# A change to a kernel

A Trainium2 kernel in raw Bass for eight cores. Each change is traced through the code before it is run; then its result is given, and at the end why.

## The inputs

The reference program's inputs, by name, type and shape, before any split over the cores:

~~~text
x: float32 [8, 512, 256]
ctx_1024: float32 [8, 1024, 256]
mask_BxSxS2_if1: int32 [8, 512, 1024]
L0_xattn_w_q: float32 [256, 256]
L0_xattn_b_q: float32 [256]
L0_xattn_w_k: float32 [256, 256]
L0_xattn_b_k: float32 [256]
L0_xattn_w_v: float32 [256, 256]
L0_xattn_b_v: float32 [256]
L0_xattn_w_o: float32 [256, 256]
L0_xattn_b_o: float32 [256]
L0_ffn_w_gate: float32 [704, 256]
L0_ffn_w_up: float32 [704, 256]
L0_ffn_w_down: float32 [256, 704]
~~~

## The kernel

This version passes the check below.

~~~python
import numpy as np
def build(nc, io):
    from concourse import mybir
    from contextlib import ExitStack
    f32, bf16, i32 = mybir.dt.float32, mybir.dt.bfloat16, mybir.dt.int32
    ALU, ACT, AX = mybir.AluOpType, mybir.ActivationFunctionType, mybir.AxisListType
    P = 128
    TT, D = io["x"].shape[1:]
    S = TT * P
    S2 = io["ctx"].shape[3] * 2
    H, DK = 16, 16
    KT = S2 // P
    DC = D // P
    HM = P // DK
    MT = H // HM
    PAR = 2
    GH = P // 32
    G = MT * PAR
    SETS = G * KT
    RING = 6
    NPROB = 3
    BLK = 16
    I = io["w_gate_up"].shape[1] // DC // 2
    IK = io["w_down"].shape[1] // D
    IW = [min(P, I - P * k) for k in range(IK)]
    CH = [256, 256, I - 512]
    HIDOFF = [0, 256, 512]
    GUOFF = [0, 512, 1024]
    CUT = 384
    PARTS = ((0, CUT), (CUT, I))
    EPS = 1e-5
    NEG = -1e9
    ROOM = 40.0
    SCALE = DK ** -0.5
    MAGIC = 1.5 * 2.0 ** 22
    QSTEPS = 9
    UNTIE = 1.0 - 2.0 ** -22
    WPIECE = 704
    NWP = DC * 2 * I // WPIECE
    DPIECE = IK * D // 2
    WARM = 11
    def gate_up(t):
        return [("gu", t, ch) for ch in range(len(CH))]
    def turned(t):
        return [("th", t, part) for part in range(2)]
    F_STEPS = [("op", 0), ("op", 1), ("op", 2), ("op", 3), ("tq", 0)] + gate_up(0) + [("tq", 1)] + gate_up(1) + turned(0) + \
        [("dn", 0), ("tq", 2)] + gate_up(2) + turned(1) + [("dn", 1), ("tq", 3)] + gate_up(3) + turned(2) + [("dn", 2)] + \
        turned(3) + [("dn", 3)]
    FI = {st: k for k, st in enumerate(F_STEPS)}
    GUS = [st for st in F_STEPS if st[0] == "gu"]
    BANKS = 8
    with ExitStack() as ctx:
        def sb(name, shape, dt=f32):
            return ctx.enter_context(nc.sbuf_tensor(name, shape, dt))
        def pb(name, shape, dt=f32):
            return ctx.enter_context(nc.psum_tensor(name, shape, dt))
        def sem(name):
            return ctx.enter_context(nc.semaphore(name))
        ident, ones8, ones = sb("ident", [P, P]), sb("ones8", [HM, P]), sb("ones", [P, 1])
        neghalf, warm = sb("neghalf", [P, 1]), sb("warm", [P, 512], bf16)
        primed = sb("primed", [P, 1])
        headsum, pm = sb("headsum", [P, HM], bf16), sb("pm", [P, PAR])
        bqk = sb("bqk", [P, 2 * MT])
        bv, bo = sb("bv", [P, D]), sb("bo", [P, D])
        wqT, wkT, wvT, woT = (sb(n, [P, DC, D]) for n in ("wqT", "wkT", "wvT", "woT"))
        wgu_raw, wguT = sb("wgu_raw", [P, DC * 2 * I]), sb("wguT", [P, DC, 2 * I])
        wd_raw, wdT = sb("wd_raw", [P, IK * D]), sb("wdT", [P, IK, D])
        xres, xn = sb("xres", [P, TT, D]), sb("xn", [P, TT, D])
        stat, mv, rstd = sb("stat", [P, TT, 6]), sb("mv", [P, TT, 2]), sb("rstd", [P, TT])
        xT, cT = sb("xT", [P, DC, S]), sb("cT", [P, 2, DC, 512])
        kT, qf = sb("kT", [P, MT, S2]), sb("qf", [P, MT, S])
        qz = sb("qz", [P, MT, PAR, S])
        ksq, qsq = sb("ksq", [P, MT, S2], bf16), sb("qsq", [P, MT, S], bf16)
        peak, bound, diag = sb("peak", [HM, MT, 3]), sb("bound", [HM, MT]), sb("diag", [HM, MT, HM])
        bsh = sb("bsh", [P, MT, HM])
        v_aug = sb("v_aug", [P, KT, H, DK + 1])
        prob = sb("prob", [P, NPROB, GH, S])
        oT, oden, oc = sb("oT", [P, S]), sb("oden", [P, S // 32]), sb("oc", [P, S])
        on = sb("on", [P, MT, S])
        mask_in, mins = sb("mask_in", [P, TT, S2], i32), sb("mins", [P, TT])
        flags, flagcol, flag_word = sb("flags", [P, 4]), sb("flagcol", [P, 1]), sb("flag_word", [1, 2], i32)
        g_mask, g_keep, g_prob, g_probT = (prob[:, k // 2, 2 * (k % 2):2 * (k % 2) + 2, :].rearrange("p a s -> p (a s)") for k in range(4))
        g_max, g_den = sb("g_max", [P, 2]), sb("g_den", [P, 2])
        g_v = mask_in[:, 0:2, :].rearrange("p t s -> p (t s)").bitcast(f32).rearrange("p (k e) -> p k e", k=KT)
        x2, y, xq = (sb(n, [P, TT, D]) for n in ("x2", "y", "xq"))
        hid, qm = sb("hid", [P, TT, I]), sb("qm", [P, 2, DPIECE])
        hqT, xqT = sb("hqT", [P, TT, IK, P]), sb("xqT", [P, TT, DC, P])
        stat2, mv2, negm = sb("stat2", [P, TT, 6]), sb("mv2", [P, TT, 2]), sb("negm", [P, TT])
        rstd2, rscale, rfac = sb("rstd2", [P, TT]), sb("rscale", [P, TT, 2]), sb("rfac", [P, 2])
        qsc, qrs = sb("qsc", [P, TT, (D + I) // BLK]), sb("qrs", [P, TT, (D + I) // BLK])
        wsc, wrs = (sb(n, [P, (DC * 2 * I + IK * D) // BLK]) for n in ("wsc", "wrs"))
        score = pb("score", [P, RING, S])
        o_ps, bankM = pb("o_ps", [P, S]), pb("bankM", [P, 512])
        def f_bank_of(k):
            u = k % BANKS
            return score[:, u, :] if u < RING else (o_ps, bankM)[u - RING][:]
        x_loaded = [sem(f"x_loaded{u}") for u in range(2)]
        ctx_loaded = [sem(f"ctx_loaded{u}") for u in range(2)]
        wk_loaded, wq_loaded, wv_loaded, wo_loaded, wd_loaded = (sem(f"w_{n}_loaded") for n in ("k", "q", "v", "o", "d"))
        bqk_loaded, bv_loaded, bo_loaded = (sem(f"b_{n}_loaded") for n in ("qk", "v", "o"))
        wgu_loaded = [sem(f"w_gu_loaded{u}") for u in range(2)]
        mask_loaded = [sem(f"mask_loaded{u}") for u in range(2)]
        id0, id_ready, head_cut, head_ready, neg_ready, vones_ready, o_zeroed, ones_ready, warm_ready, fac_ready = (
            sem(n) for n in ("id0", "id_ready", "head_cut", "head_ready", "neg_ready", "vones_ready", "o_zeroed",
                             "ones_ready", "warm_ready", "fac_ready"))
        mv_ready, eps_added, rstd_ready, xn_ready = (sem(n) for n in ("mv_ready", "eps_added", "rstd_ready", "xn_ready"))
        xt_filled, xt0_kept, xt1_kept = sem("xt_filled"), sem("xt0_kept"), sem("xt1_kept")
        k_filled, k_kept, k_squared = sem("k_filled"), sem("k_kept"), sem("k_squared")
        q_filled, q_kept, q_squared, qz_ready = (sem("q_" + n) for n in ("filled", "kept", "squared", "z_ready"))
        k1_filled, k1_kept, k1_squared = sem("k1_filled"), sem("k1_kept"), sem("k1_squared")
        n_filled, n_taken, diag_ready, b_filled, b_ready = (sem(n) for n in ("n_filled", "n_taken", "diag_ready", "b_filled", "b_ready"))
        v_filled, v_taken = sem("v_filled"), sem("v_taken")
        qk_done, exp_done, pv_done, o_free, o_norm = (sem(n) for n in ("qk_done", "exp_done", "pv_done", "o_free", "o_norm"))
        wgu_ready, wd_ready = sem("wgu_ready"), sem("wd_ready")
        flagcol_ready, fl_filled, flag_ready = (sem(n) for n in ("flagcol_ready", "fl_filled", "flag_ready"))
        g_loaded, g_score, g_free, g_shifted, g_exp, g_scaled, g_turned, g_copied, g_out, g_kept, dve_g = (
            sem("g_" + n) for n in ("loaded", "score", "free", "shifted", "exp", "scaled", "turned", "copied", "out", "kept", "dve"))
        f_filled, f_copied, f_taken, f_tanh, xres_ready, moments, mv2_ready, negm_ready, xc_ready = (
            sem(n) for n in ("f_filled", "f_copied", "f_taken", "f_tanh", "xres_ready", "moments", "mv2_ready", "negm_ready", "xc_ready"))
        eps2_added, rstd2_ready, rscale_ready, xq_ready, hq_ready = (
            sem(n) for n in ("eps2_added", "rstd2_ready", "rscale_ready", "xq_ready", "hq_ready"))
        y_stored, dve_chain, passed = sem("y_stored"), sem("dve_chain"), sem("passed")
        block = ctx.enter_context(nc.Block())
        def f_freed(eng, k):
            gu = F_STEPS[k][0] == "gu"
            eng.wait_ge(f_taken if gu else f_copied, sum((st[0] == "gu") == gu for st in F_STEPS[:k + 1]))
        def piece(k):
            if k < NWP:
                n, lo, raw, dst = WPIECE, k * WPIECE, wgu_raw, wguT[:].rearrange("p c n -> p (c n)")
                b = lo // BLK
            else:
                n, lo, raw, dst = DPIECE, (k - NWP) * DPIECE, wd_raw, wdT[:].rearrange("p k n -> p (k n)")
                b = (NWP * WPIECE + lo) // BLK
            return b, n // BLK, raw[:, lo:lo + n], dst[:, lo:lo + n]
        def blocks_of(ap):
            return ap.rearrange("p (k e) -> p k e", e=BLK)
        def each(ap):
            return ap.unsqueeze(2).to_broadcast([P, ap.shape[1], BLK])
        def stand(eng):
            eng.sem_inc(passed, 1)
        def alone(eng, s, value):
            eng.wait_ge(s, value)
            stand(eng)
        def flag_of(eng):
            alone(eng, flag_ready, 1)
            return eng.value_load(flag_word[0:1, 0:1], min_val=0, max_val=1)
        @block.sync
        def _(sp):
            def load(dst, src, s):
                sp.dma_start(dst, src).then_inc(s, 16)
            load(xres[:, 0:2, :], io["x"][:, 0:2, :], x_loaded[0])
            load(cT[:, 0], io["ctx"][:, 0], ctx_loaded[0])
            load(xres[:, 2:4, :], io["x"][:, 2:4, :], x_loaded[1])
            load(cT[:, 1], io["ctx"][:, 1], ctx_loaded[1])
            load(wvT[:], io["w_v"], wv_loaded)
            load(bv[:], io["b_v"].partition_broadcast(P), bv_loaded)
            for u in range(2):
                cols = slice(DC * I * u, DC * I * (u + 1))
                load(wgu_raw[:, cols], io["w_gate_up"][:, cols], wgu_loaded[u])
            load(bo[:], io["b_o"].partition_broadcast(P), bo_loaded)
            load(wd_raw[:], io["w_down"], wd_loaded)
            for u in range(2):
                load(mask_in[:, 2 * u:2 * u + 2, :], io["mask"][:, 2 * u:2 * u + 2, :], mask_loaded[u])
            load(woT[:], io["w_o"], wo_loaded)
            flag = flag_of(sp)
            with sp.If(flag > 0):
                alone(sp, o_norm, MT)
                for t in range(TT):
                    alone(sp, g_kept, H * t + 1)
                    load(g_mask.bitcast(i32), io["mask"][:, t, :], g_loaded)
                alone(sp, g_loaded, 16 * TT)
            out = io["out"].rearrange("(t p) d -> p t d", p=P)
            for t in range(TT):
                f_freed(sp, FI[("dn", t)])
                sp.dma_start(out[:, t, :], y[:, t, :]).then_inc(y_stored, 16)
            sp.wait_ge(y_stored, 16 * TT)
        @block.gpsimd
        def _(pool):
            nc.gpsimd.memset(ident[:], 0.0).then_inc(id0, 1)
            nc.gpsimd.memset(headsum[:], 1.0).then_inc(id0, 1)
            nc.gpsimd.memset(neghalf[:], -0.5).then_inc(neg_ready, 1)
            pool.wait_ge(id0, 2)
            nc.gpsimd.affine_select(out=ident[:], in_=ident[:], compare_op=ALU.not_equal, fill=1.0, base=0,
                                    pattern=[[-1, P]], channel_multiplier=1).then_inc(id_ready, 1)
            nc.gpsimd.affine_select(out=headsum[:], in_=headsum[:], compare_op=ALU.is_ge, fill=0.0,
                                    base=0, pattern=[[-DK, HM]], channel_multiplier=1).then_inc(head_cut, 1)
            pool.wait_ge(head_cut, 1)
            nc.gpsimd.affine_select(out=headsum[:], in_=headsum[:], compare_op=ALU.is_ge, fill=0.0,
                                    base=DK - 1, pattern=[[DK, HM]], channel_multiplier=-1).then_inc(head_ready, 1)
            nc.gpsimd.memset(rfac[:, 0:1], 1.0 / 6.0).then_inc(fac_ready, 1)
            nc.gpsimd.memset(rfac[:, 1:2], UNTIE).then_inc(fac_ready, 1)
            nc.gpsimd.memset(v_aug[:, :, :, DK:DK + 1], 1.0).then_inc(vones_ready, 1)
            def inv_std(var, out, added, ready, n):
                nc.gpsimd.tensor_scalar(out, var, EPS, None, ALU.add).then_inc(added, 1)
                pool.wait_ge(added, n + 1)
                nc.gpsimd.tensor_tensor(out, out, neghalf[:].to_broadcast([P, out.shape[1]]), ALU.pow).then_inc(ready, 1)
            pool.wait_ge(neg_ready, 1)
            for u in range(2):
                pool.wait_ge(mv_ready, u + 1)
                inv_std(mv[:, 2 * u:2 * u + 2, 1], rstd[:, 2 * u:2 * u + 2], eps_added, rstd_ready, u)
            pool.wait_ge(xn_ready, TT)
            pool.wait_ge(bo_loaded, 16)
            for t in range(TT):
                nc.gpsimd.tensor_tensor(xres[:, t, :], xres[:, t, :], bo[:], ALU.add).then_inc(xres_ready, 1)
            pool.wait_ge(fac_ready, 2)
            for t in range(TT):
                pool.wait_ge(mv2_ready, t + 1)
                inv_std(mv2[:, t, 1:2], rstd2[:, t:t + 1], eps2_added, rstd2_ready, t)
                pool.wait_ge(rstd2_ready, t + 1)
                nc.gpsimd.tensor_tensor(rscale[:, t, :], rfac[:], rstd2[:, t:t + 1].to_broadcast([P, 2]), ALU.mult).then_inc(rscale_ready, 1)
        @block.scalar
        def _(act):
            def load(dst, src, s):
                act.dma_start(dst, src).then_inc(s, 16)
            load(wkT[:], io["w_k"], wk_loaded)
            load(bqk[:], io["b_qk"], bqk_loaded)
            load(wqT[:], io["w_q"], wq_loaded)
            act.wait_ge(ones_ready, 1)
            nc.scalar.activation(primed[:], ones[:], ACT.Exp)
            def keep_k(half):
                act.wait_ge(k_filled, half + 1)
                if half == 0:
                    act.wait_ge(bqk_loaded, 16)
                nc.scalar.activation(kT[:, 0, 512 * half:512 * (half + 1)], score[:, 4 + half, :], ACT.Identity,
                                     bias=bqk[:, MT:MT + 1]).then_inc(k_kept, 1)
            def square_k(half):
                act.wait_ge(k_kept, half + 1)
                cols = slice(512 * half, 512 * (half + 1))
                nc.scalar.activation(ksq[:, 0, cols], kT[:, 0, cols], ACT.Square).then_inc(k_squared, 1)
            keep_k(0)
            act.wait_ge(xt_filled, 1)
            nc.scalar.copy(xT[:, 0, :], score[:, 0, :]).then_inc(xt0_kept, 1)
            square_k(0)
            keep_k(1)
            square_k(1)
            act.wait_ge(q_filled, 1)
            nc.scalar.activation(qf[:, 0, :], score[:, 2, :], ACT.Identity, bias=bqk[:, 0:1]).then_inc(q_kept, 1)
            act.wait_ge(q_kept, 1)
            nc.scalar.activation(qsq[:, 0, :], qf[:, 0, :], ACT.Square).then_inc(q_squared, 1)
            for s in range(GH * SETS):
                t, j = divmod(s, GH)
                m, par = divmod(t // KT, PAR)
                act.wait_ge(qk_done, s + 1)
                if s % (GH * KT * PAR) == 0:
                    act.wait_ge(b_ready, m + 1)
                if t >= NPROB:
                    act.wait_ge(pv_done, t - NPROB + 1)
                h = PAR * j + par
                nc.scalar.activation(prob[:, t % NPROB, j, :], score[:, s % RING, :], ACT.Exp, scale=SCALE,
                                     bias=bsh[:, m, h:h + 1]).then_inc(exp_done, 1)
            flag = flag_of(act)
            with act.If(flag > 0):
                for r in range(H * TT):
                    alone(act, g_shifted, r + 1)
                    nc.scalar.activation(g_prob, g_prob, ACT.Exp, bias=g_max[:, 1:2], scale=SCALE,
                                         accum_out=g_den[:, 0:1]).then_inc(g_exp, 1)
            for st in F_STEPS:
                k, kind, t = FI[st], st[0], st[1]
                bank = f_bank_of(k)
                act.wait_ge(f_filled, k + 1)
                if kind == "op":
                    act.wait_ge(moments, t + 1)
                    act.wait_ge(negm_ready, t + 1)
                    nc.scalar.activation(xq[:, t, :], bank[:, 0:D], ACT.Identity, bias=negm[:, t:t + 1]).then_inc(xc_ready, 1)
                    nc.scalar.copy(x2[:, t, :], bank[:, 0:D]).then_inc(f_copied, 1)
                elif kind == "dn":
                    nc.scalar.copy(y[:, t, :], bank[:, 0:D]).then_inc(f_copied, 1)
                elif kind == "tq":
                    nc.scalar.copy(xqT[:, t], bank[:, 0:D].rearrange("p (c s) -> p c s", c=DC)).then_inc(f_copied, 1)
                elif kind == "gu":
                    n, o = CH[st[2]], HIDOFF[st[2]]
                    nc.scalar.activation(hid[:, t, o:o + n], bank[:, 0:n], ACT.Tanh, scale=0.5).then_inc(f_tanh, 1)
                elif st[2] == 0:
                    nc.scalar.copy(hqT[:, t, 0:3, :].rearrange("p k t -> p (k t)"), bank[:, 0:3 * P]).then_inc(f_copied, 1)
                else:
                    nc.scalar.copy(hqT[:, t, 3:5, :].rearrange("p k t -> p (k t)"), bank[:, 0:2 * P])
                    nc.scalar.copy(hqT[0:IW[5], t, 5, :], bank[0:IW[5], 2 * P:3 * P]).then_inc(f_copied, 1)
        @block.vector
        def _(dve):
            count = [0]
            def link(ins):
                count[0] += 1
                ins.then_inc(dve_chain, 1)
                dve.wait_ge(dve_chain, count[0])
            def round_stage(k, v, sc, rs, m, pre):
                if k == 0:
                    return nc.vector.tensor_reduce(sc, blocks_of(v), AX.X, ALU.max, apply_absolute_value=True)
                if k == 1:
                    return nc.vector.tensor_scalar(sc, sc, pre[0], 1e-12, ALU.mult, ALU.max)
                if k == 2:
                    return nc.vector.reciprocal(rs, sc)
                if k == 3:
                    return nc.vector.scalar_tensor_tensor(blocks_of(v), blocks_of(v), pre[1], each(rs), ALU.mult, ALU.mult)
                if k == 4:
                    return nc.vector.tensor_scalar(m.bitcast(i32), v.bitcast(i32), 0x7F800000, None, ALU.bitwise_and)
                if k == 5:
                    return nc.vector.tensor_scalar(m, m, 1.0, MAGIC, ALU.max, ALU.mult)
                if k == 6:
                    return nc.vector.tensor_tensor(v, v, m, ALU.add)
                if k == 7:
                    return nc.vector.tensor_tensor(v, v, m, ALU.subtract)
                return nc.vector.tensor_tensor(blocks_of(v), blocks_of(v), each(sc), ALU.mult)
            def rounded(tiles, ready, lag=0):
                done = [0] * len(tiles)
                for step in range(QSTEPS + lag * (len(tiles) - 1)):
                    for i, (v, sc, rs, m, pre) in enumerate(tiles):
                        k = step - lag * i
                        if 0 <= k < QSTEPS:
                            if k > 0:
                                dve.wait_ge(dve_chain, done[i])
                            ins = round_stage(k, v, sc, rs, m, pre)
                            if k == QSTEPS - 1:
                                ins.then_inc(ready, 1)
                            else:
                                count[0] += 1
                                done[i] = count[0]
                                ins.then_inc(dve_chain, 1)
            def weight(ks):
                u = ks[0] // 2
                dve.wait_ge(wgu_loaded[u] if u < 2 else wd_loaded, 16)
                tiles = []
                for i, k in enumerate(ks):
                    b, nb, raw, _ = piece(k)
                    tiles.append((raw, wsc[:, b:b + nb], wrs[:, b:b + nb], qm[:, i, 0:raw.shape[1]], (1.0 / 6.0, UNTIE)))
                rounded(tiles, dve_chain)
                count[0] += len(ks)
                dve.wait_ge(dve_chain, count[0])
                for k in ks:
                    _, _, raw, dst = piece(k)
                    nc.vector.transpose(dst, raw).then_inc(wgu_ready if k < NWP else wd_ready, 1)
            def normalise(u):
                dve.wait_ge(x_loaded[u], 16)
                for t in (2 * u, 2 * u + 1):
                    ins = nc.vector.bn_stats(stat[:, t, :], xres[:, t, :])
                link(ins)
                for t in (2 * u, 2 * u + 1):
                    ins = nc.vector.bn_aggr(mv[:, t, :], stat[:, t, :])
                ins.then_inc(mv_ready, 1)
            def scaled(u):
                dve.wait_ge(mv_ready, u + 1)
                dve.wait_ge(rstd_ready, u + 1)
                for t in (2 * u, 2 * u + 1):
                    nc.vector.tensor_scalar(xn[:, t, :], xres[:, t, :], mv[:, t, 0:1], rstd[:, t:t + 1],
                                            ALU.subtract, ALU.mult).then_inc(xn_ready, 1)
            def peak_of(n, m, col, bank):
                dve.wait_ge(n_filled, n)
                nc.vector.tensor_reduce(peak[:, m, col:col + 1], bank[0:HM, :], AX.X, ALU.max).then_inc(n_taken, 1)
            def spread(m):
                dve.wait_ge(n_taken, 3 * (m + 1))
                link(nc.vector.scalar_tensor_tensor(bound[:, m:m + 1], peak[:, m, 0:1], peak[:, m, 1:2], peak[:, m, 2:3],
                                                    ALU.max, ALU.add))
                nc.vector.tensor_scalar(diag[:, m, :], ident[0:HM, 0:HM], bound[:, m:m + 1], -0.5 * SCALE,
                                        ALU.mult, ALU.mult).then_inc(diag_ready, 1)
            def shifts(m):
                dve.wait_ge(b_filled, m + 1)
                nc.vector.tensor_copy(bsh[:, m, :], bankM[:, 0:HM]).then_inc(b_ready, 1)
            def parity(m):
                for par in range(PAR):
                    nc.vector.tensor_scalar(qz[:, m, par, :], qf[:, m, :], pm[:, par:par + 1], None, ALU.mult).then_inc(qz_ready, 1)
            def keep_v(kt):
                if kt == 0:
                    dve.wait_ge(bv_loaded, 16)
                    dve.wait_ge(vones_ready, 1)
                dve.wait_ge(v_filled, kt + 1)
                bank = score[:, 4 + kt, 0:D] if kt < 2 else bankM[:, 0:D]
                nc.vector.tensor_tensor(v_aug[:, kt, :, 0:DK], bank.rearrange("p (h e) -> p h e", e=DK),
                                        bv[:].rearrange("p (h e) -> p h e", e=DK), ALU.add).then_inc(v_taken, 1)
            def keep_k1(n):
                dve.wait_ge(k1_filled, n + 1)
                dst, sq = (kT[:, 1, 512 * n:512 * (n + 1)], ksq[:, 1, 512 * n:512 * (n + 1)]) if n < 2 else (qf[:, 1, :], qsq[:, 1, :])
                b = MT + 1 if n < 2 else 1
                nc.vector.tensor_scalar(dst, bankM[:], bqk[:, b:b + 1], None, ALU.add).then_inc(k1_kept, 1)
                dve.wait_ge(k1_kept, n + 1)
                nc.vector.tensor_tensor(sq, dst, dst, ALU.mult).then_inc(k1_squared, 1)
            def look(u):
                dve.wait_ge(mask_loaded[u], 16)
                for t in (2 * u, 2 * u + 1):
                    ins = nc.vector.tensor_reduce(mins[:, t:t + 1], mask_in[:, t, :], AX.X, ALU.min)
                link(ins)
            def flag_inputs():
                link(nc.vector.tensor_reduce(flags[:, 0:1], mins[:], AX.X, ALU.min))
                dve.wait_ge(b_ready, MT)
                link(nc.vector.tensor_reduce(flags[:, 1:2], bsh[:].rearrange("p m e -> p (m e)"), AX.X, ALU.min))
                link(nc.vector.tensor_scalar(flags[:, 2:3], flags[:, 0:1], 1.0, None, ALU.is_ge))
                link(nc.vector.tensor_scalar(flags[:, 3:4], flags[:, 1:2], -ROOM, None, ALU.is_ge))
                link(nc.vector.tensor_tensor(flagcol[:], flags[:, 2:3], flags[:, 3:4], ALU.mult))
                nc.vector.tensor_scalar(flagcol[:], flagcol[:], -1.0, 1.0, ALU.mult, ALU.add).then_inc(flagcol_ready, 1)
            def flag_out():
                dve.wait_ge(fl_filled, 1)
                link(nc.vector.tensor_scalar(flag_word[:, 0:1], bankM[0:1, 0:1], 0.5, None, ALU.is_gt))
                nc.vector.tensor_copy(flag_word[:, 1:2], flag_word[:, 0:1]).then_inc(flag_ready, 1)
            def o_step(g, q0=0, q1=S):
                m, par = divmod(g, PAR)
                dve.wait_ge(pv_done, KT * (g + 1))
                t1, t2 = (o[:, q0:q1].rearrange("p (c r) -> p c r", r=32) for o in (oT, oc))
                den = oden[:, q0 // 32:q1 // 32]
                turn = nc.vector.transpose(oT[:, q0:q1], o_ps[:, q0:q1])
                link(turn)
                if q1 == S:
                    dve.sem_inc(o_free, 1)
                link(nc.vector.reciprocal(den.unsqueeze(2), t1[:, :, DK:DK + 1]))
                link(nc.vector.tensor_tensor(t2[:, :, DK * par:DK * (par + 1)], t1[:, :, 0:DK],
                                             den.unsqueeze(2).to_broadcast([P, (q1 - q0) // 32, DK]), ALU.mult))
                if par == 1:
                    nc.vector.transpose(on[:, m, q0:q1], oc[:, q0:q1]).then_inc(o_norm, 1)
            def general(dve_flag):
                with dve.If(dve_flag > 0):
                    done = [0]
                    def chain(ins):
                        done[0] += 1
                        ins.then_inc(dve_g, 1)
                        alone(dve, dve_g, done[0])
                    alone(dve, o_norm, MT + 1)
                    chain(nc.vector.tensor_copy(g_v.rearrange("p k (h e) -> p k h e", e=DK), v_aug[:, :, :, 0:DK]))
                    for t in range(TT):
                        alone(dve, g_loaded, 16 * (t + 1))
                        chain(nc.vector.tensor_scalar(g_keep, g_mask.bitcast(i32), 0, None, ALU.not_equal))
                        neg = -NEG / SCALE
                        chain(nc.vector.tensor_scalar(g_mask, g_keep, neg, -neg, ALU.mult, ALU.add))
                        for h in range(H):
                            r, m, j, par = t * H + h, h // HM, h % HM // PAR, h % PAR
                            alone(dve, g_score, r + 1)
                            nc.vector.tensor_tensor(g_prob[:, 0:512], score[:, 0, :], g_keep[:, 0:512], ALU.mult)
                            nc.vector.tensor_tensor(g_prob[:, 512:S2], score[:, 1, :], g_keep[:, 512:S2], ALU.mult).then_inc(g_free, 1)
                            alone(dve, g_free, r + 1)
                            chain(nc.vector.tensor_tensor(g_prob, g_prob, g_mask, ALU.add))
                            chain(nc.vector.tensor_reduce(g_max[:, 0:1], g_prob, AX.X, ALU.max))
                            nc.vector.tensor_scalar(g_max[:, 1:2], g_max[:, 0:1], -SCALE, None, ALU.mult).then_inc(g_shifted, 1)
                            alone(dve, g_exp, r + 1)
                            chain(nc.vector.reciprocal(g_den[:, 1:2], g_den[:, 0:1]))
                            nc.vector.tensor_scalar(g_prob, g_prob, g_den[:, 1:2], None, ALU.mult).then_inc(g_scaled, 1)
                            alone(dve, g_turned, r + 1)
                            nc.vector.tensor_copy(g_probT[:, 0:512], score[:, 0, :])
                            nc.vector.tensor_copy(g_probT[:, 512:S2], score[:, 1, :]).then_inc(g_copied, 1)
                            alone(dve, g_out, r + 1)
                            rows, cols = slice(32 * j, 32 * j + 32), slice(t * P, (t + 1) * P)
                            if par == 0:
                                ins = nc.vector.tensor_scalar(on[rows, m, cols], score[rows, 2, 0:P], pm[rows, 0:1], None, ALU.mult)
                            else:
                                ins = nc.vector.scalar_tensor_tensor(on[rows, m, cols], score[rows, 2, 0:P], pm[rows, 1:2], on[rows, m, cols],
                                                                     ALU.mult, ALU.add)
                            ins.then_inc(g_kept, 1)
                            alone(dve, g_kept, r + 2)
                    dve.sem_inc(o_norm, 1)
            def project(t):
                k = FI[("op", t)]
                dve.wait_ge(f_filled, k + 1)
                nc.vector.bn_stats(stat2[:, t, :], f_bank_of(k)[:, 0:D]).then_inc(moments, 1)
                dve.wait_ge(moments, t + 1)
                nc.vector.bn_aggr(mv2[:, t, :], stat2[:, t, :]).then_inc(mv2_ready, 1)
                dve.wait_ge(mv2_ready, t + 1)
                nc.vector.tensor_scalar(negm[:, t:t + 1], mv2[:, t, 0:1], -1.0, None, ALU.mult).then_inc(negm_ready, 1)
            def inputs(ts, lag=0):
                nb = D // BLK
                tiles = []
                for i, t in enumerate(ts):
                    dve.wait_ge(xc_ready, t + 1)
                    dve.wait_ge(rscale_ready, t + 1)
                    tiles.append((xq[:, t, :], qsc[:, t, 0:nb], qrs[:, t, 0:nb], qm[:, i, 0:D], (rscale[:, t, 0:1], rscale[:, t, 1:2])))
                rounded(tiles, xq_ready, lag)
            def hidden(t, ch):
                k = FI[("gu", t, ch)]
                n, o = CH[ch], HIDOFF[ch]
                hg, bank = hid[:, t, o:o + n], f_bank_of(k)
                dve.wait_ge(f_tanh, GUS.index(("gu", t, ch)) + 1)
                link(nc.vector.scalar_tensor_tensor(hg, hg, 1.0, bank[:, 0:n], ALU.add, ALU.mult))
                nc.vector.scalar_tensor_tensor(hg, hg, 0.5, bank[:, n:2 * n], ALU.mult, ALU.mult).then_inc(f_taken, 1)
            def hidden_quantised(t):
                f_freed(dve, FI[("gu", t, 2)])
                b0 = D // BLK
                tiles = []
                for lo, hi in PARTS:
                    bs = slice(b0 + lo // BLK, b0 + hi // BLK)
                    tiles.append((hid[:, t, lo:hi], qsc[:, t, bs], qrs[:, t, bs], qm[:, t % 2, lo:hi], (1.0 / 6.0, UNTIE)))
                rounded(tiles, hq_ready)
            nc.vector.memset(warm[:], 0.0).then_inc(warm_ready, 1)
            nc.vector.memset(ones[:], 1.0).then_inc(ones_ready, 1)
            nc.vector.memset(ones8[:], 1.0).then_inc(ones_ready, 1)
            nc.vector.memset(o_ps[:], 0.0).then_inc(o_zeroed, 1)
            dve.sem_inc(g_kept, 1)
            dve.wait_ge(head_ready, 1)
            nc.vector.tensor_reduce(pm[:], headsum[:].rearrange("p (a b) -> p b a", b=PAR), AX.X, ALU.add)
            normalise(0)
            normalise(1)
            scaled(0)
            scaled(1)
            dve.wait_ge(xt_filled, 2)
            nc.vector.tensor_copy(xT[:, 1, :], score[:, 1, :]).then_inc(xt1_kept, 1)
            peak_of(1, 0, 0, bankM)
            dve.wait_ge(q_kept, 1)
            parity(0)
            peak_of(2, 0, 1, score[:, 3, :])
            peak_of(3, 0, 2, bankM)
            spread(0)
            keep_v(0)
            shifts(0)
            keep_v(1)
            keep_v(2)
            keep_v(3)
            keep_v(4)
            keep_v(5)
            keep_v(6)
            keep_v(7)
            weight((0, 1))
            o_step(0)
            keep_k1(0)
            weight((2, 3))
            keep_k1(1)
            keep_k1(2)
            dve.wait_ge(k1_kept, 3)
            parity(1)
            for n, col in ((4, 0), (5, 1), (6, 2)):
                peak_of(n, 1, col, bankM)
            spread(1)
            shifts(1)
            o_step(1)
            look(0)
            look(1)
            flag_inputs()
            flag_out()
            weight((4, 5))
            o_step(2)
            for q0 in range(0, S, 256):
                o_step(3, q0, q0 + 256)
            general(flag_of(dve))
            for t in range(TT):
                project(t)
            inputs((0, 1), 2)
            inputs((2, 3), 2)
            for t in range(TT):
                for ch in range(len(CH)):
                    hidden(t, ch)
                hidden_quantised(t)
        @block.tensor
        def _(pe):
            def mm(out, lhsT, rhs, start=True, stop=True):
                return nc.tensor.matmul(out, lhsT, rhs, start=start, stop=stop)
            def project_k(bank, m, half):
                for c in range(DC):
                    ins = mm(bank, wkT[:, c, m * P:(m + 1) * P], cT[:, half, c, :], c == 0, c == DC - 1)
                return ins
            def project_q(bank, m):
                for c in range(DC):
                    ins = mm(bank, wqT[:, c, m * P:(m + 1) * P], xT[:, c, :], c == 0, c == DC - 1)
                return ins
            def project_v(kt):
                if kt < 2:
                    pe.wait_ge(k_kept, kt + 1)
                elif kt == 2:
                    pe.wait_ge(b_ready, 1)
                else:
                    pe.wait_ge(v_taken, kt)
                if kt == 0:
                    pe.wait_ge(wv_loaded, 16)
                bank = score[:, 4 + kt, 0:D] if kt < 2 else bankM[:, 0:D]
                for c in range(DC):
                    ins = mm(bank, cT[:, kt // 4, c, kt % 4 * P:(kt % 4 + 1) * P], wvT[:, c, :], c == 0, c == DC - 1)
                ins.then_inc(v_filled, 1)
            def norms(bank, squares):
                mm(bank[0:HM, :], headsum[:], squares).then_inc(n_filled, 1)
            def qk(t):
                g, kt = divmod(t, KT)
                m, par = divmod(g, PAR)
                if t == 0:
                    pe.wait_ge(k_kept, 1)
                    pe.wait_ge(xt0_kept, 1)
                    pe.wait_ge(xt1_kept, 1)
                    pe.wait_ge(n_taken, 2)
                if t == 1:
                    pe.wait_ge(v_taken, 2)
                if t == 4:
                    pe.wait_ge(k_kept, 2)
                if kt == 0:
                    pe.wait_ge(qz_ready, 2 * m + par + 1)
                    if m == 1:
                        pe.wait_ge(k1_kept, 2)
                for j in range(GH):
                    rows = slice(32 * j, 32 * j + 32)
                    if GH * t + j >= RING:
                        pe.wait_ge(exp_done, GH * t + j - RING + 1)
                    mm(score[:, (GH * t + j) % RING, :], kT[rows, m, kt * P:(kt + 1) * P], qz[rows, m, par, :]).then_inc(qk_done, 1)
            def pv(t):
                g, kt = divmod(t, KT)
                m, par = divmod(g, PAR)
                if t == 0:
                    pe.wait_ge(o_zeroed, 1)
                if g == 0:
                    pe.wait_ge(v_taken, kt + 1)
                elif kt == 0:
                    pe.wait_ge(o_free, g)
                pe.wait_ge(exp_done, GH * (t + 1))
                for j in range(GH):
                    ins = mm(o_ps[32 * j:32 * j + DK + 1, :], v_aug[:, kt, HM * m + PAR * j + par, :], prob[:, t % NPROB, j, :],
                             kt == 0, kt == KT - 1)
                ins.then_inc(pv_done, 1)
            def f_step(st):
                k, kind, t = FI[st], st[0], st[1]
                bank = f_bank_of(k)
                if k >= BANKS:
                    f_freed(pe, k - BANKS)
                elif k == 0:
                    pe.wait_ge(exp_done, GH * SETS)
                elif k == RING:
                    pe.wait_ge(o_free, G)
                    pe.wait_ge(flag_ready, 1)
                if kind == "op":
                    pe.wait_ge(xres_ready, t + 1)
                    mm(bank[:, 0:D], ident[:], xres[:, t, :], True, False)
                    pe.wait_ge(wo_loaded, 16)
                    pe.wait_ge(o_norm, 2 + t // 2)
                    for j in range(DC):
                        ins = mm(bank[:, 0:D], on[:, j, t * P:(t + 1) * P], woT[:, j, :], False, j == DC - 1)
                elif kind == "tq":
                    pe.wait_ge(xq_ready, t + 1)
                    for j in range(DC):
                        ins = nc.tensor.transpose(bank[:, j * P:(j + 1) * P], xq[:, t, j * P:(j + 1) * P], ident[:])
                elif kind == "gu":
                    n, o = CH[st[2]], GUOFF[st[2]]
                    pe.wait_ge(wgu_ready, NWP)
                    f_freed(pe, FI[("tq", t)])
                    for j in range(DC):
                        ins = mm(bank[:, 0:2 * n], xqT[:, t, j, :], wguT[:, j, o:o + 2 * n], j == 0, j == DC - 1)
                elif kind == "th":
                    pe.wait_ge(hq_ready, 2 * t + st[2] + 1)
                    for i, j in enumerate(range(3 * st[2], 3 * st[2] + 3)):
                        ins = nc.tensor.transpose(bank[0:IW[j], i * P:(i + 1) * P], hid[:, t, j * P:j * P + IW[j]], ident[:])
                else:
                    f_freed(pe, FI[("op", t)])
                    mm(bank[:, 0:D], ident[:], x2[:, t, :], True, False)
                    pe.wait_ge(wd_ready, 2)
                    f_freed(pe, FI[("th", t, 0)])
                    for j in range(IK):
                        if j == 3:
                            f_freed(pe, FI[("th", t, 1)])
                        ins = mm(bank[:, 0:D], hqT[0:IW[j], t, j, :], wdT[0:IW[j], j, :], False, j == IK - 1)
                ins.then_inc(f_filled, 1)
            def general(flag):
                with pe.If(flag > 0):
                    alone(pe, exp_done, GH * SETS)
                    alone(pe, o_norm, MT + 1)
                    for t in range(TT):
                        for h in range(H):
                            r, m, j, par = t * H + h, h // HM, h % HM // PAR, h % PAR
                            rows = slice(32 * j, 32 * j + 32)
                            alone(pe, g_kept, r + 1)
                            for u in range(2):
                                ins = mm(score[:, u, :], qz[rows, m, par, t * P:(t + 1) * P], kT[rows, m, u * 512:(u + 1) * 512])
                            ins.then_inc(g_score, 1)
                            alone(pe, g_scaled, r + 1)
                            for k in range(KT):
                                ins = nc.tensor.transpose(score[:, k // 4, (k % 4) * P:(k % 4 + 1) * P], g_prob[:, k * P:(k + 1) * P], ident[:])
                            ins.then_inc(g_turned, 1)
                            alone(pe, g_copied, r + 1)
                            for k in range(KT):
                                ins = mm(score[rows, 2, 0:P], g_v[:, k, P * m + 32 * j:P * m + 32 * j + 32],
                                         g_probT[:, k * P:(k + 1) * P], k == 0, k == KT - 1)
                            ins.then_inc(g_out, 1)
                    alone(pe, g_kept, H * TT + 1)
            pe.wait_ge(warm_ready, 1)
            for _ in range(WARM):
                mm(bankM[:], warm[:, 0:P], warm[:])
            pe.wait_ge(wk_loaded, 16)
            pe.wait_ge(ctx_loaded[0], 16)
            project_k(score[:, 4, :], 0, 0).then_inc(k_filled, 1)
            pe.wait_ge(id_ready, 1)
            for c in range(DC):
                for t in range(TT):
                    pe.wait_ge(xn_ready, t + 1)
                    ins = nc.tensor.transpose(score[:, c, t * P:(t + 1) * P], xn[:, t, c * P:(c + 1) * P], ident[:])
                ins.then_inc(xt_filled, 1)
            pe.wait_ge(ctx_loaded[1], 16)
            project_k(score[:, 5, :], 0, 1).then_inc(k_filled, 1)
            pe.wait_ge(head_ready, 1)
            pe.wait_ge(k_squared, 1)
            norms(bankM, ksq[:, 0, 0:512])
            pe.wait_ge(wq_loaded, 16)
            pe.wait_ge(xt0_kept, 1)
            pe.wait_ge(xt1_kept, 1)
            project_q(score[:, 2, :], 0).then_inc(q_filled, 1)
            project_v(0)
            pe.wait_ge(k_squared, 2)
            norms(score[:, 3, :], ksq[:, 0, 512:S2])
            pe.wait_ge(q_squared, 1)
            pe.wait_ge(n_taken, 1)
            norms(bankM, qsq[:, 0, :])
            for t in range(SETS + 1):
                if t < SETS:
                    qk(t)
                if t == 0:
                    pe.wait_ge(ones_ready, 2)
                    pe.wait_ge(diag_ready, 1)
                    mm(bankM[:, 0:HM], ones8[:], diag[:, 0, :]).then_inc(b_filled, 1)
                    project_v(1)
                elif t < KT - 1:
                    project_v(t + 1)
                elif t in (KT, KT + 2):
                    if t == KT:
                        pe.wait_ge(v_taken, KT)
                    else:
                        pe.wait_ge(k1_kept, 1)
                    project_k(bankM[:], 1, (t - KT) // 2).then_inc(k1_filled, 1)
                elif t == KT + 3:
                    pe.wait_ge(k1_kept, 2)
                    project_q(bankM[:], 1).then_inc(k1_filled, 1)
                elif t in (KT + 4, KT + 5):
                    n = t - KT - 4
                    if n == 0:
                        pe.wait_ge(k1_kept, 3)
                    else:
                        pe.wait_ge(n_taken, 4)
                    pe.wait_ge(k1_squared, n + 1)
                    norms(bankM, ksq[:, 1, 512 * n:512 * (n + 1)])
                elif t == KT + 6:
                    pe.wait_ge(n_taken, 5)
                    pe.wait_ge(k1_squared, 3)
                    norms(bankM, qsq[:, 1, :])
                elif t == KT + 7:
                    pe.wait_ge(diag_ready, 2)
                    mm(bankM[:, 0:HM], ones8[:], diag[:, 1, :]).then_inc(b_filled, 1)
                elif t == 3 * KT - 2:
                    pe.wait_ge(flagcol_ready, 1)
                    mm(bankM[0:1, 0:1], flagcol[:], ones[:]).then_inc(fl_filled, 1)
                if t >= 1:
                    pv(t - 1)
            general(flag_of(pe))
            for st in F_STEPS:
                f_step(st)
def blocks(w):
    n, k = w.shape
    return np.ascontiguousarray(w.reshape(n // 32, 32, k // 128, 4, 32).transpose(3, 1, 2, 0, 4)).reshape(128, -1)
def chunked(w):
    k, n = w.shape
    return np.ascontiguousarray(w.reshape(k // 128, 128, n).transpose(1, 0, 2))
def laid_out(i):
    gate, up, down = (np.asarray(i["L0_ffn_w_" + n]) for n in ("gate", "up", "down"))
    cuts = [(lo, min(lo + 256, gate.shape[0])) for lo in range(0, gate.shape[0], 256)]
    gate_up = np.concatenate([w[lo:hi] for lo, hi in cuts for w in (gate, up)])
    filled = np.zeros((down.shape[0], -(-down.shape[1] // 128) * 128), down.dtype)
    filled[:, :down.shape[1]] = down
    shared = {"w_gate_up": blocks(gate_up), "w_down": blocks(filled)}
    for n in "qkvo":
        shared[f"w_{n}"] = chunked(np.asarray(i[f"L0_xattn_w_{n}"]).T)
    shared["b_qk"] = np.ascontiguousarray(np.concatenate([np.asarray(i[f"L0_xattn_b_{n}"]).reshape(-1, 128) for n in "qk"]).T)
    for n in "vo":
        shared[f"b_{n}"] = np.ascontiguousarray(i[f"L0_xattn_b_{n}"])
    per_core = []
    for c in range(i["x"].shape[0]):
        ctx = chunked(np.asarray(i["ctx_1024"][c]).T)
        per_core.append(dict(
            shared, x=chunked(np.asarray(i["x"][c])),
            ctx=np.ascontiguousarray(ctx.reshape(128, ctx.shape[1], 2, -1).transpose(0, 2, 1, 3)),
            mask=chunked(np.asarray(i["mask_BxSxS2_if1"][c]))))
    return per_core
def kernel(**inputs):
    import concourse.bacc as bacc
    from concourse import mybir
    from concourse.bass_utils import run_bass_kernel_spmd as run
    per_core = laid_out(inputs)
    nc = bacc.Bacc("TRN2", target_bir_lowering=False, num_devices=1)
    io = {name: nc.dram_tensor(name, a.shape, mybir.dt.from_np(a.dtype), kind="ExternalInput").ap()
          for name, a in per_core[0].items()}
    io["out"] = nc.dram_tensor("out", np.asarray(inputs["x"]).shape[1:], mybir.dt.float32, kind="ExternalOutput").ap()
    build(nc, io)
    r = run(nc, per_core, core_ids=list(range(len(per_core))))
    return np.stack([r.results[c]["out"] for c in range(len(per_core))])
~~~

## The check

Each version is built for the chip and then run in the instruction-level simulator with its race detector on. The run must end, and the outputs must be finite and agree with the reference within bounds. A version can fail by a data race, a semaphore race, a deadlock, NaN or inf, wrong values, a read of memory that it has not written, or a refusal by the build. The simulator fills memory that was never written with NaN and refuses most reads of bytes that still belong to an earlier tile. The race detector takes semaphore waits and drains, with what follows from them, as order. Queue order serves between TensorE's matmuls and transposes, except in the row-tile case below; on another engine it does not order a compute instruction's write after an earlier compute instruction's read, whatever the distance. It also counts as data races, when nothing orders them, two engines on one PSUM bank and 32-partition quadrant, reads included; two matmuls from different row tiles of one tiling mode into one bank and quadrant; and two Pool instructions in which different Q7 cores both read or both write the same 16 partitions, the cores being counted from each operand's start partition. A wait on an engine's compute instruction covers its earlier compute instructions. Most reads of SBUF or PSUM bytes last written under another tensor's name are refused, padding included.

## Change 1, to the kernel above

~~~diff
--- before.py
+++ after.py
@@ -72,7 +72,7 @@
         qz = sb("qz", [P, MT, PAR, S])
         ksq, qsq = sb("ksq", [P, MT, S2], bf16), sb("qsq", [P, MT, S], bf16)
         peak, bound, diag = sb("peak", [HM, MT, 3]), sb("bound", [HM, MT]), sb("diag", [HM, MT, HM])
-        bsh = sb("bsh", [P, MT, HM])
+        bsh = sb("bsh", [P, MT, 4])
         v_aug = sb("v_aug", [P, KT, H, DK + 1])
         prob = sb("prob", [P, NPROB, GH, S])
         oT, oden, oc = sb("oT", [P, S]), sb("oden", [P, S // 32]), sb("oc", [P, S])
@@ -237,17 +237,17 @@
             nc.scalar.activation(qf[:, 0, :], score[:, 2, :], ACT.Identity, bias=bqk[:, 0:1]).then_inc(q_kept, 1)
             act.wait_ge(q_kept, 1)
             nc.scalar.activation(qsq[:, 0, :], qf[:, 0, :], ACT.Square).then_inc(q_squared, 1)
-            for s in range(GH * SETS):
-                t, j = divmod(s, GH)
+            for s in range(2 * SETS):
+                t, p = divmod(s, 2)
                 m, par = divmod(t // KT, PAR)
-                act.wait_ge(qk_done, s + 1)
-                if s % (GH * KT * PAR) == 0:
+                act.wait_ge(qk_done, t + 1)
+                if s % (2 * KT * PAR) == 0:
                     act.wait_ge(b_ready, m + 1)
                 if t >= NPROB:
                     act.wait_ge(pv_done, t - NPROB + 1)
-                h = PAR * j + par
-                nc.scalar.activation(prob[:, t % NPROB, j, :], score[:, s % RING, :], ACT.Exp, scale=SCALE,
-                                     bias=bsh[:, m, h:h + 1]).then_inc(exp_done, 1)
+                u = 2 * (s % (RING // 2))
+                nc.scalar.activation(prob[:, t % NPROB, 2 * p:2 * p + 2, :], score[:, u:u + 2, :], ACT.Exp, scale=SCALE,
+                                     bias=bsh[:, m, 2 * p + par:2 * p + par + 1]).then_inc(exp_done, 1)
             flag = flag_of(act)
             with act.If(flag > 0):
                 for r in range(H * TT):
@@ -278,6 +278,7 @@
         @block.vector
         def _(dve):
             count = [0]
+            rounded_to = [0] * (NWP + 2)
             def link(ins):
                 count[0] += 1
                 ins.then_inc(dve_chain, 1)
@@ -315,19 +316,21 @@
                                 count[0] += 1
                                 done[i] = count[0]
                                 ins.then_inc(dve_chain, 1)
-            def weight(ks):
-                u = ks[0] // 2
-                dve.wait_ge(wgu_loaded[u] if u < 2 else wd_loaded, 16)
-                tiles = []
-                for i, k in enumerate(ks):
-                    b, nb, raw, _ = piece(k)
-                    tiles.append((raw, wsc[:, b:b + nb], wrs[:, b:b + nb], qm[:, i, 0:raw.shape[1]], (1.0 / 6.0, UNTIE)))
-                rounded(tiles, dve_chain)
-                count[0] += len(ks)
-                dve.wait_ge(dve_chain, count[0])
-                for k in ks:
-                    _, _, raw, dst = piece(k)
-                    nc.vector.transpose(dst, raw).then_inc(wgu_ready if k < NWP else wd_ready, 1)
+            def weight(ks, first, end):
+                for step in range(first, end):
+                    for k in ks:
+                        b, nb, raw, dst = piece(k)
+                        if step == 0:
+                            dve.wait_ge(wgu_loaded[k // 2] if k < NWP else wd_loaded, 16)
+                        else:
+                            dve.wait_ge(dve_chain, rounded_to[k])
+                        if step == QSTEPS:
+                            nc.vector.transpose(dst, raw).then_inc(wgu_ready if k < NWP else wd_ready, 1)
+                        else:
+                            count[0] += 1
+                            rounded_to[k] = count[0]
+                            round_stage(step, raw, wsc[:, b:b + nb], wrs[:, b:b + nb], qm[:, k % 2, 0:raw.shape[1]],
+                                        (1.0 / 6.0, UNTIE)).then_inc(dve_chain, 1)
             def normalise(u):
                 dve.wait_ge(x_loaded[u], 16)
                 for t in (2 * u, 2 * u + 1):
@@ -353,7 +356,8 @@
                                         ALU.mult, ALU.mult).then_inc(diag_ready, 1)
             def shifts(m):
                 dve.wait_ge(b_filled, m + 1)
-                nc.vector.tensor_copy(bsh[:, m, :], bankM[:, 0:HM]).then_inc(b_ready, 1)
+                src = bankM[:, 0:HM].rearrange("p (pp jj par) -> p pp par jj", pp=2, jj=2)
+                nc.vector.tensor_reduce(bsh[:, m, :].rearrange("p (pp par) -> p pp par", pp=2), src, AX.X, ALU.min).then_inc(b_ready, 1)
             def parity(m):
                 for par in range(PAR):
                     nc.vector.tensor_scalar(qz[:, m, par, :], qf[:, m, :], pm[:, par:par + 1], None, ALU.mult).then_inc(qz_ready, 1)
@@ -501,25 +505,33 @@
             keep_v(5)
             keep_v(6)
             keep_v(7)
-            weight((0, 1))
+            weight((0, 1), 0, 2)
+            keep_k1(0)
+            weight((0, 1), 2, 3)
             o_step(0)
-            keep_k1(0)
-            weight((2, 3))
+            weight((0, 1), 3, 4)
             keep_k1(1)
             keep_k1(2)
             dve.wait_ge(k1_kept, 3)
             parity(1)
-            for n, col in ((4, 0), (5, 1), (6, 2)):
-                peak_of(n, 1, col, bankM)
+            peak_of(4, 1, 0, bankM)
+            weight((0, 1), 4, 5)
+            peak_of(5, 1, 1, bankM)
+            weight((0, 1), 5, 6)
+            peak_of(6, 1, 2, bankM)
             spread(1)
             shifts(1)
+            weight((0, 1), 6, 8)
             o_step(1)
+            weight((0, 1), 8, 10)
+            weight((2, 3), 0, 5)
+            o_step(2)
+            weight((2, 3), 5, 10)
             look(0)
             look(1)
             flag_inputs()
             flag_out()
-            weight((4, 5))
-            o_step(2)
+            weight((4, 5), 0, 10)
             for q0 in range(0, S, 256):
                 o_step(3, q0, q0 + 256)
             general(flag_of(dve))
@@ -566,6 +578,8 @@
                     pe.wait_ge(xt0_kept, 1)
                     pe.wait_ge(xt1_kept, 1)
                     pe.wait_ge(n_taken, 2)
+                else:
+                    pe.wait_ge(exp_done, 2 * t - 1)
                 if t == 1:
                     pe.wait_ge(v_taken, 2)
                 if t == 4:
@@ -576,9 +590,8 @@
                         pe.wait_ge(k1_kept, 2)
                 for j in range(GH):
                     rows = slice(32 * j, 32 * j + 32)
-                    if GH * t + j >= RING:
-                        pe.wait_ge(exp_done, GH * t + j - RING + 1)
-                    mm(score[:, (GH * t + j) % RING, :], kT[rows, m, kt * P:(kt + 1) * P], qz[rows, m, par, :]).then_inc(qk_done, 1)
+                    ins = mm(score[:, (GH * t + j) % RING, :], kT[rows, m, kt * P:(kt + 1) * P], qz[rows, m, par, :])
+                ins.then_inc(qk_done, 1)
             def pv(t):
                 g, kt = divmod(t, KT)
                 m, par = divmod(g, PAR)
@@ -588,7 +601,7 @@
                     pe.wait_ge(v_taken, kt + 1)
                 elif kt == 0:
                     pe.wait_ge(o_free, g)
-                pe.wait_ge(exp_done, GH * (t + 1))
+                pe.wait_ge(exp_done, 2 * t + 2)
                 for j in range(GH):
                     ins = mm(o_ps[32 * j:32 * j + DK + 1, :], v_aug[:, kt, HM * m + PAR * j + par, :], prob[:, t % NPROB, j, :],
                              kt == 0, kt == KT - 1)
@@ -599,7 +612,7 @@
                 if k >= BANKS:
                     f_freed(pe, k - BANKS)
                 elif k == 0:
-                    pe.wait_ge(exp_done, GH * SETS)
+                    pe.wait_ge(exp_done, 2 * SETS)
                 elif k == RING:
                     pe.wait_ge(o_free, G)
                     pe.wait_ge(flag_ready, 1)
@@ -636,7 +649,7 @@
                 ins.then_inc(f_filled, 1)
             def general(flag):
                 with pe.If(flag > 0):
-                    alone(pe, exp_done, GH * SETS)
+                    alone(pe, exp_done, 2 * SETS)
                     alone(pe, o_norm, MT + 1)
                     for t in range(TT):
                         for h in range(H):
@@ -717,7 +730,7 @@
                 elif t == KT + 7:
                     pe.wait_ge(diag_ready, 2)
                     mm(bankM[:, 0:HM], ones8[:], diag[:, 1, :]).then_inc(b_filled, 1)
-                elif t == 3 * KT - 2:
+                elif t == 4 * KT - 4:
                     pe.wait_ge(flagcol_ready, 1)
                     mm(bankM[0:1, 0:1], flagcol[:], ones[:]).then_inc(fl_filled, 1)
                 if t >= 1:
~~~

### Trace

1. Hunks in order.
   - `bsh` goes from `[P, MT, 8]` to `[P, MT, 4]`.
   - The ACT loop takes two banks per Exp: 64 instructions instead of 128. It touches `qk_done`, `exp_done`, `prob`, `score` and the `bsh` column.
   - `rounded_to` is added, and `weight(ks, first, end)` becomes resumable, using `dve_chain` and `qm`.
   - `shifts` becomes a min-reduce from `bankM`.
   - The DVE program is reordered.
   - `qk` gets one `exp_done` wait and one `qk_done` increment per t.
   - `pv`, `f_step` and `general` rescale their `exp_done` values.
   - The flag matmul moves from t = 22 to t = 28.

2. Constants: H = 16, HM = 8, MT = 2, PAR = 2, GH = 4, S = 512, KT = 8, G = 4, SETS = 32, RING = 6. CH and IK = 6 go with I = 704 and DC = 2, so NWP = 4 and `rounded_to` has 6 entries, for pieces 0 to 5.

3. Do the ACT banks match what `qk` wrote? Tile t writes banks (4t+j) % 6; pair s = 2t+p reads `u = 2 * (s % (RING // 2))`.
   - t = 0: banks 0,1,2,3; s = 0 gives u = 0, s = 1 gives u = 2.
   - t = 1: banks 4,5,0,1; s = 2 gives 4, s = 3 gives 0.
   - t = 31: 124 % 6 = 4, so 4,5,0,1; s = 62 gives 4, s = 63 gives 0.

   They match. Input and output are both [128, 2, 512]. The operand spans two PSUM banks, and the Trainium skill (Advanced Engine Details) says trn2 allows reading several PSUM banks with one instruction. 1024 elements lie under ScalarE's 4K PSUM limit.

4. Can `qk(t)` overwrite a bank before its Exp has read it? Matmul 4t+j replaces slot 4t+j-6, which is pair 2t-3 for j = 0,1 and pair 2t-2 for j = 2,3. The latter needs `exp_done` at 2t-1, and the line is `pe.wait_ge(exp_done, 2 * t - 1)`. At t = 1 it waits 1, and banks 0,1 belonged to pair 0. At t = 31 it waits 61, which covers pair 60. Pair 2t-1 may still be read meanwhile; it lies in the third bank pair, apart from pairs 2t and 2t+1's banks. The same wait orders different row tiles reusing one bank, because the Exp itself waited for the older matmuls. Exact, with nothing to spare.

5. Is one `qk_done` on j = 3 enough for matmuls j = 0..2, which sit in other row tiles? The Trainium skill (TensorE: Matmul & The Clock Gate) says matmuls start and end in program order, and that one increment on the last tile is sound. The check likewise takes a wait on a compute instruction as covering the engine's earlier compute instructions. The four write four distinct banks, so they do not collide with one another.

6. `prob` reuse: the Exp of tile t writes slot t % 3 after `pv_done` reaches t-2, which means `pv(t-3)` is finished. `pv(t)` waits `2 * t + 2`, both pairs of t: 2 for t = 0, 64 for t = 31. `f_step` at k = 0 and `general` wait 64, the total. No old multiple of GH remains on `exp_done`.

7. Is the shift right for each head? The head in `bankM` is h = 2j+par with j = 2pp+jj, so h = 4pp+2jj+par; `"p (pp jj par) -> p pp par jj"` reads exactly that. The innermost axis is jj and the output index is 2pp+par. ACT reads `2 * p + par`. For m: s = 32 is t = 16, g = 2, m = 1, and `s % 32 == 0` waits `b_ready` 2 there. The reduce has one PSUM input and fp32 output in SBUF, legal on VectorE. All four columns for each m are written before use.

8. Could a shared shift underflow one head? A head's shift cancels between numerator and denominator. The min is the more negative shift, so exponents stay at or below 0. The flag still takes the min over everything, with `-ROOM` = -40. Without the general path, an exponent is at least about -80, and exp gives about 1e-35, still a normal fp32. `flag_inputs` flattens the smaller `bsh` and obtains the same global min. The general path does not read `bsh`.

9. `weight` by hand, ks = (0, 1): step 0 waits `wgu_loaded[0]`, and each stage records its own `count`. The next step waits `rounded_to[k]`, so every in-place stage follows its predecessor. Step 8 is counted, and step 9 (`QSTEPS`) transposes after it. Ranges: (0,2),(2,3),(3,4),(4,5),(5,6),(6,8),(8,10) for pieces 0,1; (0,5),(5,10) for 2,3; (0,10) for 4,5. Each step runs once. `wgu_ready` reaches 4 and `wd_ready` 2. The old uncounted final increment has gone together with its `count[0] += len(ks)`, so `link` stays in step.

10. Does `qm` collide between groups? Pieces use `qm[:, k % 2]`. Piece 0's last `qm` read is step 7, awaited before step 8. Pieces 2,3 first write `qm` at step 4, after that. Pieces 4,5 follow pieces 2,3 in the same manner. The o-steps use `oT`, `oden`, `oc`; the unlinked transpose reading `oc` in `o_step(1)` is covered by the linked first transpose of `o_step(2)` before `oc` is rewritten.

11. Does the start deadlock? `qk(1)` needs `exp_done` 1, hence `b_ready` 1, hence `b_filled` 1, issued at t = 0 after `qk(0)`. DVE reaches `shifts(0)` after `keep_v(0)`, whose matmul came before the loop. `qk(1)`'s `v_taken` 2 needs `project_v(1)`, also issued at t = 0.

12. Middle: `keep_k1(0)` needs the t = 8 projection, issued before `pv(7)`; `o_step(0)` then needs `pv_done` 8, from `pv(7)`, also t = 8. `pv(8)` at t = 9 waits `o_free` 1. `keep_k1(1)`, `keep_k1(2)` and the peaks follow t = 10 to 14; `spread(1)` feeds t = 15. `o_step(1)` needs `pv(15)` at t = 16, by which time `shifts(1)` has its matmul. No cycle.

13. End: `o_step(2)` needs `pv(23)` at t = 24 and releases `pv(24)` at t = 25. Only later comes `flag_inputs`, and the flag matmul waits for it at t = 28, so the later placement is needed. `flag_out` needs that matmul; `o_step(3)` needs `pv(31)` at t = 32. `bankM`'s earlier reader `shifts(1)` precedes `flagcol_ready` through `b_ready`.

14. Weighing: no place led to a fault. The riskiest new access is `qk(t)` writing banks of pair 2t-2 under one wait, closed by `pe.wait_ge(exp_done, 2 * t - 1)`. The reduce over a 4-D view is a small build risk. The forecast is that the version passes.

Verdict before the run: it passes the check (chance of passing: 90 in 100).

### Result

The version passed the check. It also gave the right result on a Trainium2 chip.

## Why change 1 passed

A near version deadlocked:

~~~text
DeadlockException: Deadlock detected!
simulate(): machine quiescent with 53 timeline(s) still parked — deadlock:
  core 0 I-137: parked on SemWait { wait: SyncWait { sync_type: semaphore, id: 177, ant_name: Some("mv2_ready"), wait_mode: sem_ge_imm, wait_value: Some(1), wait_reg: None }, receive_overhead_ns: 35 }
  core 0 I-317: parked on SemWait { wait: SyncWait { sync_type: semaphore, id: 150, ant_name: Some("qk_done"), wait_mode: sem_ge_imm, wait_value: Some(24), wait_reg: None }, receive_overhead_ns: 4 }
[cut]
~~~

From that version to this one:

~~~diff
--- before.py
+++ after.py
@@ -731,5 +731,5 @@
                     pe.wait_ge(diag_ready, 2)
                     mm(bankM[:, 0:HM], ones8[:], diag[:, 1, :]).then_inc(b_filled, 1)
-                elif t == 3 * KT - 2:
+                elif t == 4 * KT - 4:
                     pe.wait_ge(flagcol_ready, 1)
                     mm(bankM[0:1, 0:1], flagcol[:], ones[:]).then_inc(fl_filled, 1)
~~~

The place where it could most easily break is the tensor queue waiting on a flag that the reordered vector program now produces later. After change 1 the vector engine runs `o_step(2)` before `flag_inputs()`. `o_step(2)` has `dve.wait_ge(pv_done, KT * (g + 1))`, which is 24, met by `pv(23)`, issued on trip t = 24. `flagcol_ready` therefore cannot come before that trip. `elif t == 4 * KT - 4:` puts `pe.wait_ge(flagcol_ready, 1)` at t = 28, after `pv(23)`; `flag_out()` then precedes `o_step(3)`, so no cycle remains.

The near version, differing only in that line, kept `3 * KT - 2`, t = 22. There the tensor queue stops after `qk(22)`, with `qk_done` at 23 and `pv(21)` not issued, while the vector engine waits for 24 of `pv_done`. The message fits: I-317 is parked on `qk_done` at 24, ScalarE's wait for t = 23. I-137, on `mv2_ready`, is Pool waiting downstream. The tensor and vector waits themselves are likely in the cut lines. The original kernel was safe at t = 22 because there `flag_out()` stood before `o_step(2)`.

The rule comes from the code and the message: an engine must not wait for a result that depends on its own later instruction. On the chip this version gave the right result; no chip run of the near one is given.

The trace in hindsight. The forecast was right. Step 13 decided it: `o_step(2)` needs `pv(23)` at t = 24, `flag_inputs` follows it, and the flag matmul waits at t = 28, "so the later placement is needed". Recounted, those trips agree, and the near version's deadlock confirms the need. Step 4's wait, `exp_done` at 2t-1, covers pairs 0 to 2t-2, which is what the reused banks require.

The pass settles step 14's doubt whether the build takes the 4-D reduce view, and step 3's Exp across two PSUM banks. Step 14 named the `qk` bank reuse as the riskiest access, but the near run bears on the order closed in step 13.

To carry over. When a change moves work on one engine ahead of the increment another engine waits for, count the loop trip on which each prerequisite is issued, and check that the wait stands after that trip in the waiting engine's own queue.
